# A change to a kernel

A Trainium2 kernel in raw Bass. Each change is traced through the code before it is run; then its result is given, and at the end why.

## The inputs

From the reference program:

~~~python
kernel_name = 'mk_audio_tower_d2_tok_audfeat512_r4_1dc763'
~~~

The reference program's inputs, by name, type and shape:

~~~text
x: float32 [64, 256, 64]
L0_tok_weight: float32 [128, 192]
L0_tok_bias: float32 [1, 128]
L0_attn_W_v: float32 [128, 128]
L0_attn_W_theta: float32 [128, 128]
L0_ffn_Wq: float32 [1024, 128]
L0_ffn_bq: float32 [1024]
L0_ffn_keys: float32 [8, 2, 128, 64]
L0_ffn_w_down_embed: float32 [16384, 128]
L0_ffn_w_up_embed: float32 [16384, 128]
L1_attn_Wq: float32 [128, 512]
L1_attn_Wk: float32 [128, 512]
L1_attn_Wv: float32 [128, 512]
L1_attn_Wo: float32 [512, 128]
L1_attn_bo: float32 [128]
L1_ffn_attn_w: float32 [128, 1]
L1_ffn_attn_b: float32 [1]
L1_ffn_gate_w: float32 [128, 8]
L1_ffn_gate_b: float32 [8]
L1_ffn_w1: float32 [8, 128, 512]
L1_ffn_b1: float32 [8, 512]
L1_ffn_w2: float32 [8, 512, 128]
L1_ffn_b2: float32 [8, 128]
~~~

## The kernel

This version passes the check below. Parts that the changes do not touch are left out, as marked.

~~~python
from contextlib import ExitStack
import concourse.bass as bass
from concourse import mybir
F32 = mybir.dt.float32
BF16 = mybir.dt.bfloat16
I32 = mybir.dt.int32
U32 = mybir.dt.uint32
ALU = mybir.AluOpType
ACT = mybir.ActivationFunctionType
AX = mybir.AxisListType
B, FRAMES, FEAT = 64, 256, 64
CTX = 3
N = 85
D = 128
KIN = CTX * FEAT // 2
HEADS, EXP, TOPK = 8, 128, 8
ROW = 2 * D
LH, LD = 8, 64
E, HID = 8, 512
HB = HID // D
LN_EPS = 1e-5
CLIP = 1e-3
DEN_EPS = 1e-9
NB = 3
GROUPS = B // NB
REST = B - GROUPS * NB
GT = NB * N
UNITS = 4
UR = HEADS * TOPK // UNITS
QSUM = 384
MAGIC = 0x5F3759DF
NEWTON = 3
EO = 4
USES = 3 * E
def tower(nc, xg, xl, tok_w, tok_b, wv_t, wth_t, pq_w, pq_b, pkeys, table, aq, ak, av, ao, abo,
          pool_w, pool_b, gate_w, gate_b, w1, b1, w2, b2, out, out_last):
    ctx = ExitStack()
    with ctx:
        def sb(name, shape, dt=F32):
            return ctx.enter_context(nc.sbuf_tensor(name, shape, dt))
        def bank(name):
            return ctx.enter_context(nc.psum_tensor(name, [128, 512], F32))
        def sem(name):
            return ctx.enter_context(nc.semaphore(name))
# ... lines 45 to 61 left out
        b1_s = sb("b1_s", [D, E, HB])
        b2_s = sb("b2_s", [D, E])
        ident = sb("ident", [128, 128])
        ones = sb("ones", [128, 128])
        ones3 = sb("ones3", [128, 128], BF16)
        mean_col = sb("mean_col", [N, 1])
        causal = sb("causal", [N, N])
        iota8 = sb("iota8", [128, 8])
        halves = sb("halves", [D, 2])
        own_batch = sb("own_batch", [NB, NB, E])
        x_s = sb("x_s", [KIN, 2, GT])
        h0 = sb("h0", [N, NB, D])
        z0 = sb("z0", [N, NB, D])
        z0t = sb("z0t", [D, NB, N])
        gram = sb("gram", [D, NB, D])
        zmean = sb("zmean", [D, NB])
        gv = sb("gv", [D, NB, D])
        rmean = sb("rmean", [1, NB, D])
        kv = sb("kv", [D, NB, D])
        h1 = sb("h1", [N, NB, D])
        st0 = sb("st0", [N, NB, 6])
        mv0 = sb("mv0", [N, NB, 2])
        nw0 = sb("nw0", [N, 4, NB])
        h1p = sb("h1p", [128, 2, D])
        hres = sb("hres", [128, 2, D])
        q_s = sb("q_s", [128, D])
        qt_s = sb("qt_s", [D, 128])
        st1 = sb("st1", [128, 6])
        mv1 = sb("mv1", [128, 2])
        nw1 = sb("nw1", [128, 5, 1])
        sc = sb("sc", [128, 2 * HEADS, EXP])
        s8 = sb("s8", [128, 2 * HEADS, TOPK])
        i8 = sb("i8", [128, 2 * HEADS, TOPK], U32)
        i8f = sb("i8f", [128, 2 * HEADS, TOPK])
        pair = sb("pair", [128, HEADS, TOPK, TOPK])
        best = sb("best", [128, HEADS, TOPK])
        pos = sb("pos", [128, HEADS, TOPK], U32)
        ab = sb("ab", [128, 2, HEADS * TOPK], U32)
        hit = sb("hit", [128, 2 * HEADS, TOPK, TOPK])
        iab = sb("iab", [128, 2, HEADS * TOPK])
        idx = sb("idx", [128, 2, HEADS * TOPK], U32)
        es = sb("es", [128, HEADS, TOPK])
        den = sb("den", [128, 2, HEADS])
        smh = sb("smh", [128, 2, HEADS * TOPK])
        ring = sb("ring", [128, UNITS, UR, ROW])
        spare = ring[0:1, 2:4, :, :].rearrange("p u k d -> p (u k d)")
        cb = spare[:, 0:2048]
        cbr = spare[:, 2048:4096]
        cbp = spare[:, 4096:6144].bitcast(BF16).rearrange("p (a n) -> p a n", a=2)
        xu = sb("xu", [128, 4, UR])
        th = sb("th", [128, UR])
        vu = sb("vu", [128, UNITS, UR])
        usum = sb("usum", [128, D])
        h2p = sb("h2p", [128, 2, D])
        h2 = sb("h2", [N, NB, D])
        st2 = sb("st2", [N, NB, 6])
        mv2 = sb("mv2", [N, NB, 2])
        nw2 = sb("nw2", [N, 4, NB])
        z2 = sb("z2", [N, NB, D])
        z2t = sb("z2t", [D, GT])
        kt = sb("kt", [D, HB, GT])
        mx = sb("mx", [N, NB, LH])
        qe = sb("qe", [N, NB, LH, LD])
        vx = sb("vx", [N, NB, LH, LD + 1])
        qt = sb("qt", [D, NB, HB, N])
        sm = sb("sm", [N, 2, HB, N])
        dn = sb("dn", [N, NB, 3, LH])
        at_s = qe
        att = qt
        h3 = sb("h3", [N, NB, D])
        z3 = sb("z3", [N, NB, D])
        z3t = sb("z3t", [D, NB, N])
        pw = sb("pw", [1, NB, N])
        pmx = sb("pmx", [1, 2, NB])
        pz = sb("pz", [D, NB, N])
        pooled = sb("pooled", [D, NB])
        gl = sb("gl", [NB, 6, E])
        g1 = sb("g1", [NB, 4])
        gi = sb("gi", [NB, E], U32)
        gd = sb("gd", [NB, NB, E])
        gb = sb("gb", [D, NB, E])
        ht = sb("ht", [D, 2, HB, GT])
        eo = sb("eo", [D, EO, NB, N])
        h3t = sb("h3t", [D, NB, N])
        acc = sb("acc", [D, NB, N])
        S = [bank("bank_s0"), bank("bank_s1")]
        U = bank("bank_u")
        Q = bank("bank_q")
        G = [bank("bank_l0"), bank("bank_l1")]
        X = [bank("bank_x0"), bank("bank_x1")]
        qrep = Q[:, 0:2 * D].rearrange("p (j d) -> p j d", j=2)
        qtp = S[0][:, 0:128]
        tokens_loaded = sem("tokens_loaded")
        loaded = sem("loaded")
        late_loaded = sem("late_loaded")
        split_moved = sem("split_moved")
        consts = sem("consts")
        pool_order = sem("pool_order")
        setup_ps = sem("setup_ps")
        setup_ck = sem("setup_ck")
        setup_cb = sem("setup_cb")
        setup_dve = sem("setup_dve")
        x_in = sem("x_in")
        a_tok = sem("a_tok")
        a_h0 = sem("a_h0")
        a_dve = sem("a_dve")
        a_z0 = sem("a_z0")
        a_gram_ps = sem("a_gram_ps")
        a_gram = sem("a_gram")
        a_gv_ps = sem("a_gv_ps")
        a_gv = sem("a_gv")
        a_kv_ps = sem("a_kv_ps")
        a_kv = sem("a_kv")
        a_out_ps = sem("a_out_ps")
        a_h1 = sem("a_h1")
        packed = sem("packed")
        t_dve = sem("t_dve")
        t_q = sem("t_q")
        t_qt_ps = sem("t_qt_ps")
        t_qt = sem("t_qt")
        t_qrep = sem("t_qrep")
        t_kept = sem("t_kept")
        t_sc_ps = sem("t_sc_ps")
        t_sc = sem("t_sc")
        t_idx = sem("t_idx")
        t_es = sem("t_es")
        t_ee = sem("t_ee")
        gathered = [sem(f"gathered{u}") for u in range(UNITS)]
        u_dve = sem("u_dve")
        u_arg = sem("u_arg")
        u_th = sem("u_th")
        u_v = sem("u_v")
        u_up = sem("u_up")
        u_sum = sem("u_sum")
        t_red = sem("t_red")
        t_h2 = sem("t_h2")
        unpacked = sem("unpacked")
        l_dve = sem("l_dve")
        l_z2 = sem("l_z2")
        l_z2t_ps = sem("l_z2t_ps")
        l_z2t = sem("l_z2t")
        l_q_ps = sem("l_q_ps")
        l_qs = sem("l_qs")
        l_qe = sem("l_qe")
        l_k_ps = sem("l_k_ps")
        l_k = sem("l_k")
        l_v_ps = sem("l_v_ps")
        l_v = sem("l_v")
        l_qt_ps = sem("l_qt_ps")
        l_qt = sem("l_qt")
        l_s_ps = sem("l_s_ps")
        l_s = sem("l_s")
        l_a_ps = sem("l_a_ps")
        l_a = sem("l_a")
        l_at_ps = sem("l_at_ps")
        l_at = sem("l_at")
        l_o_ps = sem("l_o_ps")
        l_h3 = sem("l_h3")
        l_z3 = sem("l_z3")
        l_z3t_ps = sem("l_z3t_ps")
        l_z3t = sem("l_z3t")
        l_h3t = sem("l_h3t")
# ... lines 224 to 241 left out
        EARLY = 5 * 16
        LATE = 14 * 16
        NCONST = 11
        def expert_uses():
            uses = []
            for e in range(E):
                uses += [("hidden", e, 0)] + ([("out", e - 1, 0)] if e else []) + [("hidden", e, 1)]
            return uses + [("out", E - 1, 0)]
        uses = expert_uses()
        assert len(uses) == USES
        place = {use: i for i, use in enumerate(uses)}
        def uses_between(lo, hi):
            return list(enumerate(uses))[place["hidden", lo, 0]:place["hidden", hi, 0] if hi < E else USES]
        def first(v):
            return isinstance(v, int) and v <= 0
        def batches(g):
            return 0 if first(g) else g * NB - (NB - REST)
        def moves(g):
            return 0 if first(g) else g * 64 - 48
        class Chain:
            def __init__(self, eng, s, turn, per, short=None):
                short = per if short is None else short
                self.eng, self.s, self.n = eng, s, 0
                self.per = short if first(turn) else per
                self.base = 0 if first(turn) else turn * per - (per - short)
            def did(self, ins):
                ins.then_inc(self.s, 1)
                self.n += 1
            def wait(self, back=0):
                self.eng.wait_ge(self.s, self.base + (self.n - back))
            def end(self):
                assert self.n == self.per, (self.s, self.n, self.per)
        def run_steps(eng, step):
            def nb(g):
                return REST if g == 0 else NB if 0 < g <= GROUPS else 0
            for s in range(3):
                step(s, nb(s + 1), nb(s), nb(s - 1), nb(s - 2))
            with eng.Fori(3, GROUPS) as s:
                step(s, NB, NB, NB, NB)
            for s in range(GROUPS, GROUPS + 3):
                step(s, nb(s + 1), nb(s), nb(s - 1), nb(s - 2))
        block = ctx.enter_context(nc.Block())
        @block.sync
        def _(sp):
            def load_x(g, nb):
                if nb == NB:
                    sp.dma_start(x_s[:].rearrange("p c n -> p (c n)"), xg[bass.ds((g - 1) * KIN, KIN), :]).then_inc(x_in, 16)
                else:
                    sp.dma_start(x_s[:, :, 0:nb * N], xl.rearrange("p (c n) -> p c n", c=2)).then_inc(x_in, 16)
            def pack(g, nb):
                sp.wait_ge(a_h1, g + 1)
                sp.sem_inc(carried)
                if not first(g):
                    sp.wait_ge(t_kept, g * 2 - 1)
                    sp.sem_inc(carried)
                pieces = [(0, 0, N, 1, 0)]
                if nb == NB:
                    a = 128 - N
                    pieces = [(0, 0, N, 0, 0), (1, 0, a, 0, N), (1, a, N - a, 1, 0), (2, 0, N, 1, N - a)]
                for b, r, n, j, p in pieces:
                    sp.dma_start(h1p[p:p + n, j, :], h1[r:r + n, b, :]).then_inc(packed, 16)
            def unpack(g, j, nb):
                sp.wait_ge(t_h2, 2 * g + j)
                a = 128 - N
                if nb == REST:
                    pieces = [(0, 0, N, 0)]
                elif j == 0:
                    pieces = [(0, 0, N, 0), (1, 0, a, N)]
                else:
                    pieces = [(1, a, N - a, 0), (2, 0, N, N - a)]
                for b, r, n, p in pieces:
                    sp.dma_start(h2[r:r + n, b, :], h2p[p:p + n, j, :]).then_inc(unpacked, 16)
            def store(g, nb):
                sp.wait_ge(m_acc, g * E + E)
                sp.sem_inc(carried)
                if nb == NB:
                    sp.dma_start(out[bass.ds((g - 1) * D, D), :], acc[:].rearrange("p b n -> p (b n)")).then_inc(stored, 16)
                else:
                    sp.dma_start(out_last, acc[:, 0, :]).then_inc(stored, 16)
# ... lines 321 to 323 left out
            for dst, src in ((ring[:, 0, 0:4, :], pq_w), (ring[:, 0, 4:8, :], pkeys)):
                sp.dma_start(dst.rearrange("p a b -> p (a b)"), src).then_inc(loaded, 16)
            sp.dma_start(ring[:, 1, 0, 0:HEADS], pq_b).then_inc(loaded, 16)
            for dst, src in ((wv_s[:], wv_t), (wth_s[:], wth_t)):
                sp.dma_start(dst, src).then_inc(loaded, 16)
# ... lines 329 to 356 left out
        def _(pool):
            pool.memset(ident[:], 0.0).then_inc(pool_order, 1)
            pool.memset(ones[:], 1.0).then_inc(consts, 1)
            pool.memset(mean_col[:], 1.0 / N).then_inc(consts, 1)
# ... lines 361 to 363 left out
            pool.wait_ge(pool_order, 4)
            pool.affine_select(out=ident[:], in_=ident[:], compare_op=ALU.not_equal, fill=1.0, base=0,
                               pattern=[[-1, 128]], channel_multiplier=1).then_inc(consts, 1)
            pool.affine_select(out=causal[:], in_=causal[:], compare_op=ALU.is_ge, fill=0.0, base=0,
# ... lines 368 to 380 left out
            def gather(t, j, rows, first):
                pool.wait_ge(t_idx, t + 1)
                for u in range(UNITS):
                    if not first:
                        pool.wait_ge(u_sum, (t - 1) * UNITS + (u + 1))
                    pool.sem_inc(carried)
                    for k in range(UR):
                        c = u * UR + k
                        pool.indirect_dma_start(
                            ring[0:rows, u, k, :], None, table,
                            bass.IndirectOffsetOnAxis(ap=idx[0:rows, j, c:c + 1], axis=0)).then_inc(gathered[u], 16)
            gather(0, 1, N, True)
# ... lines 393 to 396 left out
        def _(pe):
            mm = pe.matmul
            def a_tokens(g, nb):
                pe.wait_ge(x_in, g * 16 + 16)
                if not first(g):
                    pe.wait_ge(t_sc, g * 8 - 4)
                for b in range(nb):
                    o = S[0][0:N, b * D:b * D + D]
                    mm(o, x_s[:, 0, b * N:b * N + N], tok_ws[:, 0, :], start=True, stop=False)
                    mm(o, x_s[:, 1, b * N:b * N + N], tok_ws[:, 1, :], start=False, stop=False)
                    ins = mm(o, ones[0:1, 0:N], tok_bs[:], start=False, stop=True)
                ins.then_inc(a_tok, 1)
            def a_gram_of(g, nb):
                pe.wait_ge(a_z0, g + 1)
                for b in range(nb):
                    mm(S[0][:, b * D:b * D + D], z0[:, b, :], z0[:, b, :], start=True, stop=True)
                for b in range(nb):
                    mm(S[1][:, NB * N + b:NB * N + b + 1], z0[:, b, :], mean_col[:], start=True, stop=True)
                for b in range(nb):
                    ins = pe.transpose(S[1][:, b * N:b * N + N], z0[:, b, :], ident[0:N, 0:N])
                ins.then_inc(a_gram_ps, 1)
            def a_values(g, nb):
                pe.wait_ge(a_gram, g + 1)
                for b in range(nb):
                    mm(S[0][:, b * D:b * D + D], gram[:, b, :], wv_s[:], start=True, stop=True)
                for b in range(nb):
                    ins = mm(S[1][0:1, b * D:b * D + D], zmean[:, b:b + 1], wv_s[:], start=True, stop=True)
                ins.then_inc(a_gv_ps, 1)
            def a_kv_of(g, nb):
                pe.wait_ge(a_gv, g + 1)
                mm(S[0][:, 0:nb * D], wth_s[:], gv[:, 0:nb, :].rearrange("p b d -> p (b d)"), start=True, stop=True).then_inc(a_kv_ps, 1)
            def a_out(g, nb):
                pe.wait_ge(a_kv, g + 1)
                for b in range(nb):
                    o = S[1][0:N, b * D:b * D + D]
                    mm(o, z0t[:, b, :], kv[:, b, :], start=True, stop=False)
                    ins = mm(o, ones[0:1, 0:N], rmean[:, b, :], start=False, stop=True)
                ins.then_inc(a_out_ps, 1)
            def t_turn(t, rows):
                pe.wait_ge(t_q, t + 1)
                pe.transpose(qtp[:, 0:rows], q_s[0:rows, :], ident[0:rows, 0:rows]).then_inc(t_qt_ps, 1)
            def t_scores(t, rows):
                pe.wait_ge(t_qt, t + 1)
                for c in range(4):
                    if c >= 2:
                        pe.wait_ge(t_sc, t * 4 + (c - 1))
                    cols = slice(c * 512, c * 512 + 512)
                    mm(S[c % 2][0:rows, :], qt_s[:, 0:rows], ck[:, cols], start=True, stop=False)
                    mm(S[c % 2][0:rows, :], ones3[:, 0:rows], cb3[:, cols], start=False, stop=True).then_inc(t_sc_ps, 1)
            def unit_sum(t, u, rows):
                pe.wait_ge(u_up, t * UNITS + (u + 1))
                if u == 0 and not first(t):
                    pe.wait_ge(t_red, t)
                for c in range(UR // 4):
                    ins = mm(U[0:rows, :], ident[0:rows, 0:rows], ring[0:rows, u, 4 * c:4 * c + 4, D:ROW],
                             start=(u == 0 and c == 0), stop=(u == UNITS - 1 and c == UR // 4 - 1))
                ins.then_inc(u_sum, 1)
            def l_turn(g, nb):
                pe.wait_ge(l_z2, g + 1)
                if not first(g):
                    pe.wait_ge(r_gb, g)
                for b in range(nb):
                    ins = pe.transpose(G[0][:, b * N:b * N + N], z2[:, b, :], ident[0:N, 0:N])
                ins.then_inc(l_z2t_ps, 1)
            def l_queries(g, nb, bs):
                for b in bs:
                    if b == 0:
                        pe.wait_ge(l_z2t, g + 1)
                    if b == 2:
                        pe.wait_ge(l_qs, batches(g) + 1)
                    if b < nb:
                        mm(G[(b + 1) % 2][0:N, :], z2t[:, b * N:b * N + N], aq_s[:], start=True, stop=True).then_inc(l_q_ps, 1)
            def l_keys(g, nb, half):
                n = nb * N
                if nb == NB or half == 1:
                    pe.wait_ge(l_qs, batches(g) + (2 + half if nb == NB else 1))
                for m in range(2):
                    w = ak_s[:, (2 * half + m) * D:(2 * half + m + 1) * D]
                    ins = mm(G[half][:, m * n:m * n + n], w, z2t[:, 0:n], start=True, stop=True)
                ins.then_inc(l_k_ps, 1)
            def l_values(g, nb):
                for b in range(nb):
                    if b < 2:
                        pe.wait_ge(l_k, g * 2 + (b + 1))
                    else:
                        pe.wait_ge(l_v, batches(g) + 1)
                    mm(G[b % 2][0:N, :], z2t[:, b * N:b * N + N], av_s[:], start=True, stop=True).then_inc(l_v_ps, 1)
            def l_queries_turn(g, nb):
                for b in range(nb):
                    if b == 0:
                        pe.wait_ge(l_v, batches(g) + 2) if nb == NB else pe.wait_ge(l_k, g * 2 + 2)
                    elif b == 1:
                        pe.wait_ge(l_v, batches(g) + 3)
                    else:
                        pe.wait_ge(l_qt, batches(g) + 1)
                    pe.wait_ge(l_qe, batches(g) + (b + 1))
                    for m in range(HB):
                        ins = pe.transpose(G[(b + 1) % 2][:, m * N:m * N + N],
                                           qe[:, b, 2 * m:2 * m + 2, :].rearrange("p a d -> p (a d)"), ident[0:N, 0:N])
                    ins.then_inc(l_qt_ps, 1)
            def l_scores(g, nb, b):
                for odd in range(2):
                    if b:
                        pe.wait_ge(l_a, 2 * batches(g) + (2 * b - 1 + odd))
                    elif nb == NB:
                        pe.wait_ge(l_qt, batches(g) + (2 + odd))
                    else:
                        pe.wait_ge(l_v, batches(g) + 1)
                        pe.wait_ge(l_qt, batches(g) + 1)
                    if b:
                        pe.wait_ge(l_qt, batches(g) + (b + 1))
                    elif not odd:
                        pe.wait_ge(l_qt, batches(g) + nb)
                        for bb in range(nb):
# ... lines 511 to 518 left out
            def l_weighted(g, b):
                for odd in range(2):
                    pe.wait_ge(l_s, 2 * batches(g) + (2 * b + 1 + odd))
                    for m in range(HB):
                        ins = mm(G[odd][0:N, m * (LD + 1):(m + 1) * (LD + 1)], sm[:, odd, m, :], vx[:, b, 2 * m + odd, :],
                                 start=True, stop=True)
                    ins.then_inc(l_a_ps, 1)
            def l_out(g, nb):
                for b in range(nb):
                    if b < 2:
                        pe.wait_ge(l_a, 2 * batches(g) + (2 * nb - 1 + (b if nb == NB else 1)))
                    else:
                        pe.wait_ge(l_at, batches(g) + 1)
                    for m in range(HB):
                        ins = pe.transpose(G[b % 2][:, m * N:m * N + N],
                                           at_s[:, b, 2 * m:2 * m + 2, :].rearrange("p a d -> p (a d)"), ident[0:N, 0:N])
                    ins.then_inc(l_at_ps, 1)
                for b in range(nb):
                    pe.wait_ge(l_at, batches(g) + (max(b, 1) + 1 if nb == NB else 1))
                    o = G[1][0:N, b * D:b * D + D]
                    for m in range(HB):
# ... lines 540 to 542 left out
            def l_turn_out(g, nb):
                pe.wait_ge(l_z3, g + 1)
                for b in range(nb):
                    pe.transpose(G[0][:, b * N:b * N + N], z3[:, b, :], ident[0:N, 0:N])
                for b in range(nb):
                    ins = pe.transpose(G[1][:, b * N:b * N + N], h3[:, b, :], ident[0:N, 0:N])
                ins.then_inc(l_z3t_ps, 1)
            def route(g, nb):
                n = nb * N
                pe.wait_ge(l_z3t, g + 1)
                mm(G[0][0:1, 0:n], pool_ws[:], z3t[:, 0:nb, :].rearrange("p b n -> p (b n)"), start=True, stop=True).then_inc(r_sc_ps, 1)
                pe.wait_ge(l_h3t, g + 1)
                pe.wait_ge(r_aw, g + 1)
                mm(G[1][:, 0:n], ones[0:1, :], pw[:, 0:nb, :].rearrange("p b n -> p (b n)"), start=True, stop=True).then_inc(r_aw_ps, 1)
                pe.wait_ge(r_pool, g + 1)
                mm(G[0][0:nb, 256:256 + E], pooled[:, 0:nb], gate_ws[:], start=True, stop=False)
                mm(G[0][0:nb, 256:256 + E], ones[0:1, 0:nb], gate_bs[:], start=False, stop=True).then_inc(r_gate_ps, 1)
            def spread_gates(g, nb):
                pe.wait_ge(r_gd, g + 1)
                mm(G[0][:, 320:320 + nb * E], ones[0:nb, :], gd[0:nb, 0:nb, :].rearrange("p b e -> p (b e)"), start=True, stop=True).then_inc(r_gb_ps, 1)
            def experts(g, nb, lo, hi):
                n = nb * N
                x = z3t[:, 0:nb, :].rearrange("p b n -> p (b n)")
                for i, (what, e, half) in uses_between(lo, hi):
                    if not (first(g) and i < 2):
                        pe.wait_ge(x_out, g * USES + (i - 1))
                    if what == "hidden":
# ... lines 570 to 691 left out
        def _(act):
            def copy(o, i, scale=1.0):
                return act.activation(o, i, ACT.Copy, scale=scale)
            def a_rows(g, nb):
                act.wait_ge(a_tok, g + 1)
                copy(h0[:, 0:nb, :].rearrange("p b d -> p (b d)"), S[0][0:N, 0:nb * D]).then_inc(a_h0, 1)
            def a_gram_of(g, nb):
                act.wait_ge(a_gram_ps, g + 1)
                copy(gram[:, 0:nb, :].rearrange("p b d -> p (b d)"), S[0][:, 0:nb * D])
                copy(zmean[:, 0:nb], S[1][:, NB * N:NB * N + nb])
                copy(z0t[:, 0:nb, :].rearrange("p b n -> p (b n)"), S[1][:, 0:nb * N]).then_inc(a_gram, 1)
            def a_kv_of(g, nb):
                act.wait_ge(a_gv_ps, g + 1)
                copy(rmean[:, 0:nb, :].rearrange("p b d -> p (b d)"), S[1][0:1, 0:nb * D])
                copy(gv[:, 0:nb, :].rearrange("p b d -> p (b d)"), S[0][:, 0:nb * D]).then_inc(a_gv, 1)
                act.wait_ge(a_kv_ps, g + 1)
                copy(kv[:, 0:nb, :].rearrange("p b d -> p (b d)"), S[0][:, 0:nb * D],
                     scale=1.0 / (N * float(D) ** 0.5)).then_inc(a_kv, 1)
            def t_turn(t, j, rows):
                act.wait_ge(t_q, t + 1)
                act.wait_ge(t_qt_ps, t + 1)
                copy(qt_s[:, 0:rows], qtp[:, 0:rows]).then_inc(t_qt, 1)
                copy(qrep[0:rows, j, :], q_s[0:rows, :]).then_inc(t_qrep, 1)
            def t_keep(t, j, rows):
                if not isinstance(t, int) or t >= 2:
                    act.wait_ge(t_h2, t - 1)
                copy(hres[0:rows, j, :], h1p[0:rows, j, :]).then_inc(t_kept, 1)
            def t_scores(t, rows):
                if not first(t):
                    act.wait_ge(t_idx, t)
                for c in range(4):
                    act.wait_ge(t_sc_ps, t * 4 + (c + 1))
                    copy(sc[0:rows, 4 * c:4 * c + 4, :].rearrange("p a b -> p (a b)"), S[c % 2][0:rows, :]).then_inc(t_sc, 1)
            def t_soft(t, rows):
                act.wait_ge(t_es, t + 1)
                act.activation(es[0:rows, :, :], es[0:rows, :, :], ACT.Exp).then_inc(t_ee, 1)
            def unit_tanh(t, u, rows):
                act.wait_ge(u_arg, t * UNITS + (u + 1))
                act.activation(th[0:rows, :], xu[0:rows, 2, :], ACT.Tanh, scale=0.7978845608028654).then_inc(u_th, 1)
            def unit_scale(t, u, rows):
                act.wait_ge(u_v, t * UNITS + (u + 1))
                for k in range(UR):
                    up = ring[0:rows, u, k, D:ROW]
                    ins = act.activation(up, up, ACT.Copy, scale=vu[0:rows, u, k:k + 1])
                ins.then_inc(u_up, 1)
            def l_turn(g, nb):
                n = nb * N
                act.wait_ge(l_z2t_ps, g + 1)
                copy(z2t[:, 0:n], G[0][:, 0:n]).then_inc(l_z2t, 1)
            def l_keys(g, nb, half):
                n = nb * N
                act.wait_ge(l_k_ps, g * 2 + (half + 1))
                act.activation(kt[:, 2 * half:2 * half + 2, 0:n],
                               G[half][:, 0:2 * n].rearrange("p (m n) -> p m n", m=2), ACT.Exp).then_inc(l_k, 1)
            def l_queries(g, nb):
                for b in range(nb):
                    act.wait_ge(l_qs, batches(g) + (b + 1))
                    act.activation(qe[:, b, :, :], qe[:, b, :, :], ACT.Exp).then_inc(l_qe, 1)
            def l_values(g, nb):
                for b in range(nb):
                    act.wait_ge(l_v_ps, batches(g) + (b + 1))
                    copy(vx[:, b, :, 0:LD], G[b % 2][0:N, :].rearrange("p (h d) -> p h d", h=LH)).then_inc(l_v, 1)
                for b in range(nb):
                    act.wait_ge(l_qt_ps, batches(g) + (b + 1))
                    copy(qt[:, b, :, :].rearrange("p m n -> p (m n)"), G[(b + 1) % 2][:, 0:HB * N]).then_inc(l_qt, 1)
            def l_out(g, nb):
                for b in range(nb):
                    act.wait_ge(l_at_ps, batches(g) + (b + 1))
                    copy(att[:, b, :, :].rearrange("p m n -> p (m n)"), G[b % 2][:, 0:HB * N]).then_inc(l_at, 1)
            def l_turn_out(g, nb):
                act.wait_ge(l_z3t_ps, g + 1)
                copy(z3t[:, 0:nb, :].rearrange("p b n -> p (b n)"), G[0][:, 0:nb * N]).then_inc(l_z3t, 1)
            def l_residual(g, nb):
                if not first(g):
                    act.wait_ge(m_acc, g * E - (E - 1))
                copy(h3t[:, 0:nb, :].rearrange("p b n -> p (b n)"), G[1][:, 0:nb * N]).then_inc(l_h3t, 1)
            def pool_soft(g, nb):
                act.wait_ge(r_sub, g + 1)
                act.activation(pw[:, 0:nb, :], pw[:, 0:nb, :], ACT.Exp).then_inc(r_exp, 1)
            def gate_soft(g, nb):
                act.wait_ge(r_gsub, g + 1)
                act.activation(gl[0:nb, 1, :], gl[0:nb, 0, :], ACT.Exp).then_inc(r_gexp, 1)
            def spread_gates(g, nb):
                act.wait_ge(r_gb_ps, g + 1)
                copy(gb[:, 0:nb, :].rearrange("p b e -> p (b e)"), G[0][:, 320:320 + nb * E]).then_inc(r_gb, 1)
# ... lines 777 to 887 left out
        A_SHORT, L_SHORT = 14, 39
        A_STEPS, T_STEPS, U_STEPS, L_STEPS, R_STEPS = 18, 76, 7, 55, 13
        @block.vector
        def _(dve):
            tt, ts, stt = dve.tensor_tensor, dve.tensor_scalar, dve.scalar_tensor_tensor
            def rsqrt(sets):
# ... lines 894 to 904 left out
                for _ in range(NEWTON):
# ... lines 906 to 911 left out
                    for ch, mv, v, y, a, bits in sets:
                        ch.wait()
                        ch.did(stt(y, a, 1.5, y, ALU.add, ALU.mult))
            def normalise(sets):
                for ch, src, dst, st, mv, w, nb, done in sets:
# ... lines 917 to 930 left out
            def rsqrt_rows(ch, mv, w):
                v, y, a, h = w[:, 0, :], w[:, 1, :], w[:, 2, :], w[:, 4, :]
                bits = w[:, 3, :].bitcast(U32)
                ch.did(ts(v, mv, LN_EPS, None, ALU.add))
                ch.did(ts(h, mv, LN_EPS, -0.5, ALU.add, ALU.mult))
                ch.wait(1)
                ch.did(ts(bits, v.bitcast(U32), 1, None, ALU.logical_shift_right))
                ch.wait()
                ch.did(ts(y.bitcast(I32), bits.bitcast(I32), -1.0, float(MAGIC), ALU.mult, ALU.add))
                for _ in range(NEWTON):
                    ch.wait()
                    ch.did(stt(a, y, h, y, ALU.mult, ALU.mult))
                    ch.wait()
                    ch.did(stt(y, a, 1.5, y, ALU.add, ALU.mult))
                ch.wait()
            def a_rows(g, nb):
                dve.wait_ge(a_h0, g + 1)
                return Chain(dve, a_dve, g, A_STEPS, A_SHORT), h0, z0, st0, mv0, nw0, nb, a_z0
            def l_rows(g, nb):
                dve.wait_ge(unpacked, moves(g) + (64 if nb == NB else 16))
                return Chain(dve, l_dve, g, L_STEPS, L_SHORT), h2, z2, st2, mv2, nw2, nb, l_z2
            def a_add(g, nb):
                dve.wait_ge(a_out_ps, g + 1)
                if not first(g):
                    dve.wait_ge(packed, moves(g))
                tt(h1[:, 0:nb, :].rearrange("p b d -> p (b d)"), S[1][0:N, 0:nb * D],
                   h0[:, 0:nb, :].rearrange("p b d -> p (b d)"), ALU.add).then_inc(a_h1, 1)
            def t_normalise(t, g, j, rows, nb=NB):
                r = slice(0, rows)
                ch = Chain(dve, t_dve, t, T_STEPS)
                dve.wait_ge(packed, moves(g) + (64 if nb == NB else 16))
                ch.did(dve.bn_stats(st1[r], h1p[r, j, :]))
                ch.wait()
                dve.sem_inc(carried)
                ch.did(dve.bn_aggr(mv1[r], st1[r]))
                ch.wait()
                rsqrt_rows(ch, mv1[r, 1:2], nw1[r])
                if not first(t):
                    dve.wait_ge(t_qt_ps, t)
                    dve.wait_ge(t_qrep, t)
                ts(q_s[r], h1p[r, j, :], mv1[r, 0:1], nw1[r, 1, 0:1], ALU.subtract, ALU.mult).then_inc(t_q, 1)
                return ch
            def t_best(t, rows, ch, lo, hi):
                r = slice(0, rows)
                for c in range(lo, hi):
                    dve.wait_ge(t_sc, t * 4 + (c + 1))
                    dve.sem_inc(carried)
                    for i in range(4 * c, 4 * c + 4):
                        ch.did(dve.max(s8[r, i, :], sc[r, i, :]))
                    if c > lo:
                        ch.wait(4)
                        dve.sem_inc(carried)
                        for i in range(4 * c - 4, 4 * c):
                            dve.max_index(i8[r, i, :], s8[r, i, :], sc[r, i, :]).then_inc(t_dve, 1)
                            ch.n += 1
                ch.wait()
                dve.sem_inc(carried)
                for i in range(4 * hi - 4, 4 * hi):
                    ch.did(dve.max_index(i8[r, i, :], s8[r, i, :], sc[r, i, :]))
            def t_pairs(t, rows, ch):
                r = slice(0, rows)
                ch.wait()
                shape = [rows, HEADS, TOPK, TOPK]
                ch.did(tt(pair[r], s8[r, 0:HEADS, :].unsqueeze(3).to_broadcast(shape),
                          s8[r, HEADS:2 * HEADS, :].unsqueeze(2).to_broadcast(shape), ALU.add))
                ch.wait(1)
                ch.did(dve.tensor_copy(i8f[r], i8[r]))
# ... lines 998 to 1003 left out
                for h in range(HEADS):
                    ch.did(dve.max_index(pos[r, h, :], best[r, h, :], pair[r, h, :, :].rearrange("p a b -> p (a b)")))
                tt(es[r], best[r], best[r, :, 0:1].to_broadcast([rows, HEADS, TOPK]), ALU.subtract).then_inc(t_es, 1)
                return ch
            def t_decode(t, j, rows, ch):
                r = slice(0, rows)
                ch.wait()
                flat = pos[r].rearrange("p h k -> p (h k)")
                ch.did(ts(ab[r, 0, :], flat, 3, None, ALU.logical_shift_right))
                ch.did(ts(ab[r, 1, :], flat, 7, None, ALU.bitwise_and))
                ch.wait()
                hits = hit[r].rearrange("p i k a -> p (i k) a")
                for a in range(TOPK):
                    ch.did(stt(hit[r, :, :, a], ab[r].rearrange("p i (h k) -> p (i h) k", h=HEADS), float(a),
                               i8f[r, :, a].unsqueeze(2).to_broadcast([rows, 2 * HEADS, TOPK]), ALU.is_equal, ALU.mult))
                ch.wait()
                ch.did(dve.tensor_reduce(iab[r].rearrange("p i k -> p (i k)"), hits, AX.X, ALU.add))
                ch.wait()
                stt(idx[r, j, :], iab[r, 0, :], float(EXP), iab[r, 1, :], ALU.mult, ALU.add).then_inc(t_idx, 1)
            def t_share(t, j, rows, ch):
                r = slice(0, rows)
                dve.wait_ge(t_ee, t + 1)
                ch.did(dve.tensor_reduce(den[r, 0, :], es[r], AX.X, ALU.add))
                ch.wait()
                ch.did(dve.reciprocal(den[r, 1, :], den[r, 0, :]))
                ch.wait()
                ch.did(stt(smh[r, j, :].rearrange("p (h k) -> p h k", h=HEADS), es[r], 0.5,
                           den[r, 1, :].unsqueeze(2).to_broadcast([rows, HEADS, TOPK]), ALU.mult, ALU.mult))
                ch.wait()
                ch.end()
            def unit_dots(t, j, u, rows, latest=None):
                r = slice(0, rows)
                ch = Chain(dve, u_dve, t * UNITS + u, U_STEPS)
                dve.wait_ge(gathered[u], t * (UR * 16) + UR * 16)
                if latest is not None:
                    dve.wait_ge(t_qrep, latest + 1)
                half = UR // 2
                for i in range(2):
                    w = ring[r, u, i * half:i * half + half, 0:D]
                    ch.did(tt(w, w, qrep[r, j, :].unsqueeze(1).to_broadcast([rows, half, D]), ALU.mult))
                for i in range(2):
                    ch.wait(1)
                    ch.did(dve.tensor_reduce(xu[r, 0, i * half:i * half + half], ring[r, u, i * half:i * half + half, 0:D],
                                             AX.X, ALU.add))
                ch.wait()
                ch.did(tt(xu[r, 1, :], xu[r, 0, :], xu[r, 0, :], ALU.mult))
                ch.wait()
                ch.did(ts(xu[r, 1, :], xu[r, 1, :], 0.044715, 1.0, ALU.mult, ALU.add))
                ch.wait()
                tt(xu[r, 2, :], xu[r, 1, :], xu[r, 0, :], ALU.mult).then_inc(u_arg, 1)
                ch.did(tt(xu[r, 3, :], xu[r, 0, :], smh[r, j, u * UR:u * UR + UR], ALU.mult))
                return ch
            def unit_share(t, u, rows, ch):
                r = slice(0, rows)
                dve.wait_ge(u_th, t * UNITS + (u + 1))
                ch.wait()
                stt(vu[r, u, :], th[r], 1.0, xu[r, 3, :], ALU.add, ALU.mult).then_inc(u_v, 1)
                ch.end()
            def end_tile(t, g, j, rows):
                r = slice(0, rows)
                dve.wait_ge(u_sum, t * UNITS + UNITS)
                dve.tensor_reduce(usum[r], U[r].rearrange("p (k d) -> p d k", k=4), AX.X, ALU.add).then_inc(t_red, 1)
                if j == 1 and not first(g):
                    dve.wait_ge(unpacked, moves(g))
                if j == 0 and not first(g - 1):
                    dve.wait_ge(unpacked, moves(g - 1) + 32)
                dve.wait_ge(t_kept, t + 1)
                dve.wait_ge(t_red, t + 1)
                tt(h2p[r, j, :], usum[r], hres[r, j, :], ALU.add).then_inc(t_h2, 1)
            def l_queries(g, nb, ch, bs):
                for b in bs:
                    if b >= nb:
                        continue
                    dve.wait_ge(l_q_ps, batches(g) + (b + 1))
                    q = G[(b + 1) % 2][0:N, :].rearrange("p (h d) -> p h d", h=LH)
                    ch.did(dve.tensor_reduce(mx[:, b, :], q, AX.X, ALU.max))
                    ch.wait()
                    tt(qe[:, b, :, :], q, mx[:, b, :].unsqueeze(2).to_broadcast([N, LH, LD]), ALU.subtract).then_inc(l_qs, 1)
            def l_bounds(g, nb, ch):
                dve.wait_ge(l_s_ps, 2 * batches(g) + 1)
                ch.did(ts(dn[:, 0:nb, 0, :], G[0][0:N, QSUM:QSUM + nb * LH].rearrange("p (b h) -> p b h", b=nb),
                          CLIP * float(LD) ** 0.5, None, ALU.mult))
            def l_mask(g, b):
                for odd in range(2):
                    dve.wait_ge(l_s_ps, 2 * batches(g) + (2 * b + 1 + odd))
                    tt(sm[:, odd, :, :], G[odd][0:N, 0:HB * N].rearrange("p (m n) -> p m n", m=HB),
                       causal[:].unsqueeze(1).to_broadcast([N, HB, N]), ALU.mult).then_inc(l_s, 1)
            def l_divide(g, b, ch):
                a = [G[odd][0:N, 0:HB * (LD + 1)].rearrange("p (m d) -> p m d", m=HB) for odd in range(2)]
                def heads(x, odd):
                    return x.rearrange("p (m o) -> p o m", o=2)[:, odd, :]
                ch.wait()
                for odd in range(2):
                    dve.wait_ge(l_a_ps, 2 * batches(g) + (2 * b + 1 + odd))
                    ch.did(tt(heads(dn[:, b, 1, :], odd), a[odd][:, :, LD], heads(dn[:, b, 0, :], odd), ALU.max))
                ch.wait()
                ch.did(dve.reciprocal(dn[:, b, 2, :], dn[:, b, 1, :]))
                ch.wait()
                for odd in range(2):
                    tt(at_s[:, b, :, :].rearrange("p (m o) d -> p o m d", o=2)[:, odd, :, :], a[odd][:, :, 0:LD],
                       heads(dn[:, b, 2, :], odd).unsqueeze(2).to_broadcast([N, HB, LD]), ALU.mult).then_inc(l_a, 1)
            def l_add(g, nb, ch):
                dve.wait_ge(l_o_ps, g + 1)
                tt(h3[:, 0:nb, :].rearrange("p b d -> p (b d)"), G[1][0:N, 0:nb * D],
                   h2[:, 0:nb, :].rearrange("p b d -> p (b d)"), ALU.add).then_inc(l_h3, 1)
                dve.wait_ge(l_h3, g + 1)
                normalise([(ch, h3, z3, st2, mv2, nw2, nb, l_z3)])
            def pool_scores(g, nb, ch):
                dve.wait_ge(r_sc_ps, g + 1)
                s = pw[:, 0:nb, :]
                ch.did(ts(s, G[0][0:1, 0:nb * N].rearrange("p (b n) -> p b n", b=nb), pool_bs[:], None, ALU.add))
                ch.wait()
                ch.did(dve.tensor_reduce(pmx[:, 0, 0:nb], s, AX.X, ALU.max))
                ch.wait()
                tt(s, s, pmx[:, 0, 0:nb].unsqueeze(2).to_broadcast([1, nb, N]), ALU.subtract).then_inc(r_sub, 1)
            def pool_rows(g, nb, ch):
                s = pw[:, 0:nb, :]
                dve.wait_ge(r_exp, g + 1)
                ch.did(dve.tensor_reduce(pmx[:, 0, 0:nb], s, AX.X, ALU.add))
                ch.wait()
                ch.did(dve.reciprocal(pmx[:, 1, 0:nb], pmx[:, 0, 0:nb]))
                ch.wait()
                tt(s, s, pmx[:, 1, 0:nb].unsqueeze(2).to_broadcast([1, nb, N]), ALU.mult).then_inc(r_aw, 1)
                dve.wait_ge(r_aw_ps, g + 1)
                ch.did(tt(pz[:, 0:nb, :], z3t[:, 0:nb, :], G[1][:, 0:nb * N].rearrange("p (b n) -> p b n", b=nb), ALU.mult))
                ch.wait()
                dve.tensor_reduce(pooled[:, 0:nb], pz[:, 0:nb, :], AX.X, ALU.add).then_inc(r_pool, 1)
                p = slice(0, nb)
                dve.wait_ge(r_gate_ps, g + 1)
                lg = G[0][p, 256:256 + E]
                ch.did(dve.tensor_reduce(g1[p, 0:1], lg, AX.X, ALU.max))
                ch.wait()
                ts(gl[p, 0, :], lg, g1[p, 0:1], None, ALU.subtract).then_inc(r_gsub, 1)
                ch.end()
            def gates(g, nb):
                ch = Chain(dve, r_dve, g, R_STEPS)
                p = slice(0, nb)
                dve.wait_ge(r_gexp, g + 1)
                ch.did(dve.tensor_reduce(g1[p, 1:2], gl[p, 1, :], AX.X, ALU.add))
                ch.wait()
                ch.did(dve.reciprocal(g1[p, 2:3], g1[p, 1:2]))
                ch.wait()
                ch.did(ts(gl[p, 2, :], gl[p, 1, :], g1[p, 2:3], None, ALU.mult))
                ch.wait()
                dve.sem_inc(carried)
# ... lines 1149 to 1154 left out
                ch.wait()
                ch.did(ts(gl[p, 4, :], iota8[p, :], gl[p, 3, 0:1], None, ALU.is_equal))
                ch.wait()
                ch.did(stt(gl[p, 5, :], iota8[p, :], gl[p, 3, 1:2], gl[p, 4, :], ALU.is_equal, ALU.add))
                ch.wait()
                ch.did(tt(gl[p, 4, :], gl[p, 5, :], gl[p, 2, :], ALU.mult))
                ch.wait()
                ch.did(dve.tensor_reduce(g1[p, 1:2], gl[p, 4, :], AX.X, ALU.add))
                ch.wait()
                ch.did(ts(g1[p, 3:4], g1[p, 1:2], DEN_EPS, None, ALU.add))
                ch.wait()
                ch.did(dve.reciprocal(g1[p, 2:3], g1[p, 3:4]))
                ch.wait()
                ch.did(ts(gl[p, 5, :], gl[p, 4, :], g1[p, 2:3], None, ALU.mult))
                ch.wait()
                tt(gd[p, 0:nb, :], own_batch[p, 0:nb, :], gl[p, 5, :].unsqueeze(1).to_broadcast([nb, nb, E]), ALU.mult)\
                    .then_inc(r_gd, 1)
                ch.end()
            def experts(g, nb, lo, hi):
# ... lines 1174 to 1176 left out
                for i, (what, e, _) in uses_between(lo, hi):
# ... lines 1178 to 1180 left out
                    if e > 0:
                        dve.wait_ge(m_acc, g * E + e)
                    elif not first(g):
                        dve.wait_ge(stored, g * 16)
                    before = acc if e else h3t
                    for b in range(nb):
                        ins = stt(acc[:, b, :], eo[:, e % EO, b, :], gb[:, b, e:e + 1], before[:, b, :], ALU.mult, ALU.add)
                    ins.then_inc(m_acc, 1)
            dve.memset(cb3[:], 0.0).then_inc(setup_cb, 1)
# ... lines 1190 to 1197 left out
            dve.wait_ge(setup_dve, 5)
            tt(cbr, cb, cb3[0:1, :], ALU.subtract).then_inc(setup_dve, 1)
            a_add(0, REST)
            dve.wait_ge(setup_dve, 6)
            dve.tensor_copy(cbp[:, 0, :], cbr).then_inc(setup_dve, 1)
            dve.wait_ge(setup_dve, 7)
            tt(cb, cbr, cbp[:, 0, :], ALU.subtract).then_inc(setup_dve, 1)
            dve.wait_ge(setup_dve, 8)
            dve.tensor_copy(cbp[:, 1, :], cb).then_inc(setup_cb, 1)
            ch = t_normalise(0, 0, 1, N, REST)
            t_best(0, N, ch, 0, 4)
            t_pairs(0, N, ch)
            t_decode(0, 1, N, ch)
            t_share(0, 1, N, ch)
            def step(s, nxt, cur, att, moe):
                t0 = s * 2 - 1
                rows = 128 if cur == NB else N
                if cur == NB:
                    uc = unit_dots(t0, 0, 0, 128)
                if moe:
                    gates(s - 2, moe)
                if cur == NB:
                    unit_share(t0, 0, 128, uc)
                if att:
                    end_tile(t0 - 1, s - 1, 1, 128 if att == NB else N)
                if cur == NB:
                    tc = t_normalise(t0 + 1, s, 1, 128)
                if cur == NB:
                    uc = unit_dots(t0, 0, 1, 128, t0 + 1)
                    t_best(t0 + 1, 128, tc, 0, 2)
                    unit_share(t0, 1, 128, uc)
                if moe:
                    experts(s - 2, moe, 0, 2)
                if cur == NB:
                    t_best(t0 + 1, 128, tc, 2, 4)
                    t_pairs(t0 + 1, 128, tc)
                    t_decode(t0 + 1, 1, 128, tc)
                if cur == NB:
                    uc = unit_dots(t0, 0, 2, 128)
                    t_share(t0 + 1, 1, 128, tc)
                    unit_share(t0, 2, 128, uc)
                if att and isinstance(s, int) and s == 1:
                    dve.wait_ge(late_loaded, LATE - 16)
                sets = ([l_rows(s - 1, att)] if att else []) + ([a_rows(s + 1, nxt)] if nxt else [])
                if sets:
                    normalise(sets)
                    lc = sets[0][0]
                if moe:
                    experts(s - 2, moe, 2, 4)
                if att:
                    l_queries(s - 1, att, lc, (0, 1))
                if cur == NB:
                    uc = unit_dots(t0, 0, 3, 128)
                if att:
                    l_queries(s - 1, att, lc, (2,))
                if cur == NB:
                    unit_share(t0, 3, 128, uc)
                if cur:
                    uc = unit_dots(t0 + 1, 1, 0, rows)
                if nxt:
                    a_add(s + 1, nxt)
                if moe:
                    experts(s - 2, moe, 4, 5)
                if cur:
                    unit_share(t0 + 1, 0, rows, uc)
                if nxt:
                    tc = t_normalise(t0 + 2, s + 1, 0, 128, nxt)
                if att:
                    l_bounds(s - 1, att, lc)
                    l_mask(s - 1, 0)
                    l_divide(s - 1, 0, lc)
                if cur:
                    uc = unit_dots(t0 + 1, 1, 1, rows, t0 + 2 if nxt else None)
                if att == NB:
                    l_mask(s - 1, 1)
                if nxt:
                    t_best(t0 + 2, 128, tc, 0, 2)
                if att == NB:
                    l_divide(s - 1, 1, lc)
                if cur:
                    unit_share(t0 + 1, 1, rows, uc)
                if cur == NB:
                    end_tile(t0, s, 0, 128)
                if att == NB:
                    l_mask(s - 1, 2)
                if nxt:
                    t_best(t0 + 2, 128, tc, 2, 4)
                if att == NB:
                    l_divide(s - 1, 2, lc)
                if nxt:
                    t_pairs(t0 + 2, 128, tc)
                    t_decode(t0 + 2, 0, 128, tc)
                if cur:
                    uc = unit_dots(t0 + 1, 1, 2, rows)
                if moe:
                    experts(s - 2, moe, 5, 7)
                if cur:
                    unit_share(t0 + 1, 2, rows, uc)
                if att:
                    l_add(s - 1, att, lc)
                if nxt:
                    t_share(t0 + 2, 0, 128, tc)
                if cur:
                    uc = unit_dots(t0 + 1, 1, 3, rows)
                if att:
                    pool_scores(s - 1, att, lc)
                if moe:
                    experts(s - 2, moe, 7, E)
                if cur:
                    unit_share(t0 + 1, 3, rows, uc)
                if att:
                    pool_rows(s - 1, att, lc)
            run_steps(dve, step)
def kernel(**inputs):
# ... lines 1312 to 1346 left out
    for name, v in data.items():
        v = _np.ascontiguousarray(v)
        arrays[f"in_{name}_dram"] = v
        args.append(nc.dram_tensor(f"in_{name}_dram", v.shape, _mybir.dt.from_np(v.dtype), kind="ExternalInput").ap())
    outs = []
    for i, shape in enumerate([(GROUPS * D, GT), (D, REST * N)]):
        outs.append(nc.dram_tensor(f"out_{i}_dram", shape, F32, kind="ExternalOutput").ap())
# ... lines 1354 to 1359 left out
~~~

## The check

Each version is built for the chip and then run in the instruction-level simulator with its race detector on. The run must end, and the outputs must be finite and agree with the reference within bounds. A version can fail by a data race, a semaphore race, a deadlock, NaN or inf, wrong values, a read of memory that it has not written, or a refusal by the build. The simulator fills memory that was never written with NaN and refuses most reads of bytes that still belong to an earlier tile. The race detector takes semaphore waits and drains, with what follows from them, as order. Queue order serves between TensorE's matmuls and transposes, except in the row-tile case below; on another engine it does not order a compute instruction's write after an earlier compute instruction's read, whatever the distance. It also counts as data races, when nothing orders them, two engines on one PSUM bank and 32-partition quadrant, reads included; two matmuls from different row tiles of one tiling mode into one bank and quadrant; and two Pool instructions in which different Q7 cores both read or both write the same 16 partitions, the cores being counted from each operand's start partition. A wait on an engine's compute instruction covers its earlier compute instructions. Most reads of SBUF or PSUM bytes last written under another tensor's name are refused, padding included.

## Change 1, to the kernel above

~~~diff
--- before.py
+++ after.py
@@ -86,6 +86,7 @@
         hres = sb("hres", [128, 2, D])
         q_s = sb("q_s", [128, D])
         qt_s = sb("qt_s", [D, 128])
+        qrep = sb("qrep", [128, 2, D])
         st1 = sb("st1", [128, 6])
         mv1 = sb("mv1", [128, 2])
         nw1 = sb("nw1", [128, 5, 1])
@@ -146,10 +147,8 @@
         acc = sb("acc", [D, NB, N])
         S = [bank("bank_s0"), bank("bank_s1")]
         U = bank("bank_u")
-        Q = bank("bank_q")
         G = [bank("bank_l0"), bank("bank_l1")]
         X = [bank("bank_x0"), bank("bank_x1")]
-        qrep = Q[:, 0:2 * D].rearrange("p (j d) -> p j d", j=2)
         qtp = S[0][:, 0:128]
         tokens_loaded = sem("tokens_loaded")
         loaded = sem("loaded")
@@ -1031,12 +1030,12 @@
                            den[r, 1, :].unsqueeze(2).to_broadcast([rows, HEADS, TOPK]), ALU.mult, ALU.mult))
                 ch.wait()
                 ch.end()
-            def unit_dots(t, j, u, rows, latest=None):
+            def unit_dots(t, j, u, rows):
                 r = slice(0, rows)
                 ch = Chain(dve, u_dve, t * UNITS + u, U_STEPS)
                 dve.wait_ge(gathered[u], t * (UR * 16) + UR * 16)
-                if latest is not None:
-                    dve.wait_ge(t_qrep, latest + 1)
+                if u == 0:
+                    dve.wait_ge(t_qrep, t + 1)
                 half = UR // 2
                 for i in range(2):
                     w = ring[r, u, i * half:i * half + half, 0:D]
@@ -1223,7 +1222,7 @@
                 if cur == NB:
                     tc = t_normalise(t0 + 1, s, 1, 128)
                 if cur == NB:
-                    uc = unit_dots(t0, 0, 1, 128, t0 + 1)
+                    uc = unit_dots(t0, 0, 1, 128)
                     t_best(t0 + 1, 128, tc, 0, 2)
                     unit_share(t0, 1, 128, uc)
                 if moe:
@@ -1267,7 +1266,7 @@
                     l_mask(s - 1, 0)
                     l_divide(s - 1, 0, lc)
                 if cur:
-                    uc = unit_dots(t0 + 1, 1, 1, rows, t0 + 2 if nxt else None)
+                    uc = unit_dots(t0 + 1, 1, 1, rows)
                 if att == NB:
                     l_mask(s - 1, 1)
                 if nxt:
~~~

### Trace

Step 1. The diff, hunk by hunk.
- Hunk 1 adds `qrep = sb("qrep", [128, 2, D])`: SBUF, fp32, 2*128*4 = 1024 bytes per partition.
- Hunk 2 removes PSUM bank `Q` and the `qrep` view of it.
- Hunk 3 drops the `latest` parameter and its wait in `unit_dots`. It adds `if u == 0: dve.wait_ge(t_qrep, t + 1)`.
- Hunks 4 and 5 drop the fourth-slot arguments `t0 + 1` and `t0 + 2 if nxt else None` from the two u = 1 calls.

Step 2. Names and operands. The printed users of `qrep` are ACT `copy(qrep[0:rows, j, :], q_s[0:rows, :])` and the DVE product in `unit_dots`. `Q` itself appears in printed lines only in the removed view; left-out lines are not judged. ACT may write SBUF. The DVE product reads `w` (ring) and `qrep[r, j, :]`, both in SBUF and both starting at partition 0, so the start quadrants match and the hang the Trainium skill describes on its VectorE page for two SBUF inputs in different quadrants does not arise. Both are fp32, and `[rows, half, D]` with half = 8 matches the broadcast. All `unit_dots` calls in the printed `step` now have four arguments, so the signature holds.

Step 3. Does the space suffice? The names used elsewhere and not printed as allocations number seventeen, as many as the left-out lines, but their shapes are inferred from use. Printed tensors, rounded to 32 bytes each:
- constants through `own_batch` 1984, `x_s` 2048, `h0` to `h1` 11808, the three statistics 192: 16032;
- `h1p`, `hres`, `q_s`, `qt_s` 3072 and three small ones 96: 19200;
- `sc` 8192, `s8`/`i8`/`i8f` 1536, `pair` 2048, `best`/`pos` 512, `ab` 512, `hit` 4096, `iab`/`idx` 1024, `es`/`den`/`smh` 832: 37952;
- `ring` 65536, `xu`/`th`/`vu` 576, `usum`/`h2p` 1536: 105600;
- `h2` to `dn` 27968: 133568;
- `h3` to `pooled` 6208, gate tensors 448, `ht` 8160, `eo` 4096, `h3t`/`acc` 2048: 154528.

The inferred ones: w1 and w2 32768, `ck` 8192, `cb3` 4096, four attention weights 8192, token weights 1024, `wv_s`, `wth_s`, `tok_bs` and the output bias 2048, small ones 128: 56448. That gives 210976 before and 212000 after. The skill's SBUF page puts usable space near 208 KiB, 212992 bytes. About 992 bytes remain on these inferred shapes. The sum fits, though tightly and with unseen parts.

Step 4. Is `qrep` written before it is read? ACT `t_turn(t, j, rows)` waits `t_q >= t+1`, then increments `t_qrep` on the copy.
- s = 0: t0 = -1, cur = 1. The first read is `unit_dots(0, 1, 0, N)`, which waits `t_qrep >= 1`. Tile 0 wrote rows 0 to 84 of half 1, and the read covers rows 0 to 84.
- s = 1: t0 = 1. `unit_dots(1, 0, 0)` waits `t_qrep >= 2`. Tile 1 was normalised at s = 0 through `t_normalise(t0 + 2, ...)`. Then tile 2 waits for 3.
- s = 10: t0 = 19; the waits are 20 and 21.
- s = 21: t0 = 41; the waits are 42 and 43, and tile 42 is normalised in this same step. At s = 22 cur is 0, so no read.

Reads at u = 1, 2, 3 follow the u = 0 wait on the same engine, and that wait precedes them in DVE program order. The RAW edge is closed.

Step 5. Can the new wait stop the machine? Before `unit_dots(t, ..., 0)`, DVE has passed every `t_sc >= 4t+4` in `t_best(t)`. ACT's score copies need `t_sc_ps`, which PE gives only after `t_qt >= t+1`. The `t_qrep` copy stands right after the `t_qt` copy and depends on nothing further. It needs only `q_s`, already announced by `t_q`. No cycle arises.

Step 6. Can ACT overwrite a half still being read? Half j is rewritten by tile t+2.
- Half 0: tile t0+2 is normalised after `unit_dots(t0, 0, 3, 128)`. ACT waits for `t_q >= t0+3`, incremented by a DVE instruction later than all four reads.
- Half 1: tile t0+1 is normalised in step s, while tile t0-1 was read in step s-1.

A wait on an engine's compute instruction covers its earlier compute instructions, so both WAR edges close on `act.wait_ge(t_q, t + 1)`.

Step 7. What did the removed wait protect? It kept DVE reads of tile t0 off bank Q while ACT wrote the other half. The skill's PSUM page makes the bank and quadrant the unit of collision, so disjoint columns did not help there. In SBUF the halves are bytes 0 to 511 and 512 to 1023. `unit_dots(t0, 0, 1)` may overlap ACT's copy for t0+1, yet they touch no common byte. The collision rule has no object left.

Step 8. Did anything else lean on that wait? `q_s` is rewritten in `t_normalise`, which keeps `dve.wait_ge(t_qt_ps, t)` and `dve.wait_ge(t_qrep, t)`: both readers are covered. `sc` reads wait for `t_sc`. `qt_s` is rewritten after `t_qt_ps`, hence after PE's earlier score reads. `th` and `xu` alternate by `u_arg` and `u_th`. `vu[u]` is rewritten after `gathered[u]`, which goes back to `u_sum`, then `u_up` on ACT's last scale reading it.

For PSUM, DVE reads S[1] in `a_add` after `a_out_ps`, following ACT's copies through `a_kv`. PE's transpose into S[0] follows `t_q`: for tile t0+1 DVE has already passed tile t0's `t_sc`, and for tile t0+2 it has passed `a_out_ps`. Neither order used the deleted wait.

Step 9. Semaphore counts. ACT alone increments `t_qrep` in printed lines, once per tile in tile order. Waits are monotonic, and no clear is printed. `U_STEPS` = 7 still matches: two products, two reductions, square, scale-add and the `xu[r, 3]` product. The new wait adds none.

Step 10. Values. The copy is fp32 either way, so the numbers stay the same; the only new resource is 1 KiB of SBUF.

Step 11. Weighing. No certain fault was found. The riskiest new access is the DVE read of SBUF `qrep` beside ACT's rewriting of it. It is closed by the new `dve.wait_ge(t_qrep, t + 1)` for the read and by `act.wait_ge(t_q, t + 1)` for the rewrite. What remains is the space margin, which rests on inferred shapes, and an unseen use of `Q`. The forecast is a pass.

Verdict before the run: it passes the check (chance of passing: 90 in 100).

### Result

The version passed the check. It also gave the right result on a Trainium2 chip.

## Why change 1 passed

A near version failed with a data race:

~~~text
PsumBankConflict: PSUM bank conflict (core 0): DVE READ(bank_q) and the earlier PE WRITE(bank_q) both use PSUM bank 2, partitions 0-31, and nothing orders them: the earlier instruction is PE instruction #118 and engine DVE is only synchronized with PE instructions through #92.
Prior Instruction I-1024 :  PE Matmult out=[dt.float32@bank_q_set+256:[[512, 85], [1, 128]]] in=[dt.float32@ring_set+6528:[[16384, 85], [1, 128]], dt.float32@ident_set:[[128, 85], [1, 85]]] start_tensor_calc=False stop_tensor_calc=False tile_size=(128, 128) tile_position=(0, 0) 
[cut]
~~~

From that version to this one (the hunks that bear on the fault; 8 others are left out):

~~~diff
--- before.py
+++ after.py
@@ -87,4 +87,5 @@
         q_s = sb("q_s", [128, D])
         qt_s = sb("qt_s", [D, 128])
+        qrep = sb("qrep", [128, 2, D])
         st1 = sb("st1", [128, 6])
         mv1 = sb("mv1", [128, 2])
@@ -145,9 +147,7 @@
         acc = sb("acc", [D, NB, N])
         S = [bank("bank_s0"), bank("bank_s1")]
-        Q = bank("bank_q")
+        U = bank("bank_u")
         G = [bank("bank_l0"), bank("bank_l1")]
         X = [bank("bank_x0"), bank("bank_x1")]
-        qrep = Q[:, 0:2 * D].rearrange("p (j d) -> p j d", j=2)
-        U = Q[:, 2 * D:3 * D]
         qtp = S[0][:, 0:128]
         tokens_loaded = sem("tokens_loaded")
~~~

The easiest place to break was the life of `qrep`: DVE reads it for four units while ACT refills a half for a later tile. `if u == 0: dve.wait_ge(t_qrep, t + 1)` orders the first read, and later units follow on DVE. The refill of a half waits in ACT's `act.wait_ge(t_q, t + 1)`, and that increment comes after the half's earlier reads. The two halves share no bytes in SBUF.

The near version kept `qrep = Q[:, 0:2 * D]` and put `U = Q[:, 2 * D:3 * D]` in the same bank. Its PE write goes to `bank_q_set+256`, which is `U`. The ring offset 6528 is 4096 + 9*256 + 128, so unit 1, k = 9, and 85 rows point to tile 0. The message does not print the DVE instruction; it is likely the `qrep` read in `unit_dots` of a later unit, since its waits on `gathered[u]` and `t_qrep` do not cover that sum. Disjoint columns do not help. The deciding rule, two engines on one PSUM bank and quadrant need an order, is in the message and the PSUM page. Here `qrep` is in SBUF and `U = bank("bank_u")` stands alone. The kernel before this change also passed, protected by separate banks for `Q` and `U`.

The trace in hindsight. Steps 4, 6 and 7 decided it: the write before the read, the refill after the reads, and no PSUM bank left to share. Step 1 is false in "fourth-slot arguments": the dropped `t0 + 1` and `t0 + 2 if nxt else None` were the fifth arguments of `unit_dots`. Step 3 rested on inferred shapes for seventeen unprinted tensors; its sums recount to 210976, 212000 and 992 left. The pass settles that the buffer fits and that no unseen line needs `Q`. It does not confirm the inferred shapes themselves. The simulator pass and the correct chip run are separate results, and both are reported.

To carry over. When an operand shared by ACT and DVE moves from a PSUM bank to SBUF, check the first read's wait and the refill after the last read by bytes; while it stays in PSUM, check every engine that touches the same bank and quadrant, whatever the columns.
